# A change to a kernel

A Trainium2 kernel in raw Bass. Each change is traced through the code before it is run; then its result is given, and at the end why.

## The inputs

From the reference program:

~~~python
kernel_name = 'mk_flamingo_gated_d1_seqx_r2_12b81b'
~~~

The reference program's inputs, by name, type and shape:

~~~text
x: float32 [16, 512, 512]
ctx_2048: float32 [16, 512, 1024]
itok_Bx1_68_817: int32 [16, 1]
g_xattn: float32 [1]
g_ffn: float32 [1]
L0_xattn_b: float32 [512]
L0_ffn_w1: float32 [8, 512, 256]
L0_ffn_b1: float32 [8, 256]
L0_ffn_w2: float32 [8, 256, 512]
L0_ffn_b2: float32 [8, 512]
L0_ffn_centroids: float32 [8, 512]
L0_ffn_w_route: float32 [8, 512]
~~~

## The kernel

This version passes the check below. Parts that the changes do not touch are left out, as marked.

~~~python
from contextlib import ExitStack
import concourse.bass as bass
from concourse import mybir
F32 = mybir.dt.float32
F32R = mybir.dt.float32r
I32 = mybir.dt.int32
BF16 = mybir.dt.bfloat16
ALU = mybir.AluOpType
ACT = mybir.ActivationFunctionType
AX = mybir.AxisListType
P = 128
HG = 4
STEPS_IN_BODY = 8
LN_EPS = 1e-5
NORM_EPS = 1e-12
MASK = -1e12
ROUND = float(3 << 22)
RSQRT_BITS = float(0x5F3759DF)
FAR = float(1 << 20)
BEYOND = float(1 << 16)
class Step:
    def __init__(self, rnd, l, groups):
        self.rnd, self.l, self.groups = rnd, l, groups
    def on(self, off):
        return self.rnd is not None or 0 <= self.l + off < self.groups
    def count(self, per, off, k):
        v = per * (self.l + off) + k
        return v if self.rnd is None else self.rnd * (per * STEPS_IN_BODY) + v
    def batch(self, per, off, k):
        v = per * ((self.l + off) // 4) + k
        return v if self.rnd is None else self.rnd * (per * STEPS_IN_BODY // 4) + v
    def pair(self, per, off, k):
        v = per * ((self.l + off) // 2) + k
        return v if self.rnd is None else self.rnd * (per * STEPS_IN_BODY // 2) + v
    def bpair(self, per, off, k):
        v = per * ((self.l + off) // 8) + k
        return v if self.rnd is None else self.rnd * (per * STEPS_IN_BODY // 8) + v
    def g(self, off=0):
        return (self.l + off) % 4
class Block:
    def __init__(self, rnd, h):
        self.rnd, self.h, self.first = rnd, h, rnd is None
# ... lines 43 to 46 left out
    def par(self, off=0):
        return off % 2 if self.first else (1 - self.h + off) % 2
    def pair(self, per, k, off=0):
        return per * (off // 2 + k) if self.first else self.rnd * per + per * ((self.h - 1 + off) // 2 + k)
    def block(self, off):
        return off if self.first else self.rnd * 2 + (self.h - 1 + off)
    def steps(self, per, off, k):
        return per * off + k if self.first else self.rnd * (2 * per) + (per * (self.h - 1 + off) + k)
TURNS = [("TQ", 3), ("XT", -5), ("MT", 1), ("TK", 3), ("DT", -1), ("OT", -1), ("LG", -5)]
FIRST, LAST = -8, 7
RSQRT_STEPS = 13
def rsqrt(dve, y, t, v, done, at, first=0, last=RSQRT_STEPS):
    for k in range(first, last):
        if k == 0:
            dve.tensor_scalar(y.bitcast(I32), v.bitcast(I32), -0.5, RSQRT_BITS, ALU.mult, ALU.add).then_inc(done, 1)
            continue
        dve.wait_ge(done, at(k))
        if k % 4 == 1:
            dve.tensor_tensor(t, y, y, ALU.mult).then_inc(done, 1)
        elif k % 4 == 2:
            dve.tensor_tensor(t, t, v, ALU.mult).then_inc(done, 1)
        elif k % 4 == 3:
            dve.tensor_scalar(t, t, -0.5, 1.5, ALU.mult, ALU.add).then_inc(done, 1)
        else:
            dve.tensor_tensor(y, y, t, ALU.mult).then_inc(done, 1)
def turn_table(groups):
    table, k = {}, 0
    for n in range(FIRST, groups + LAST):
        for name, off in TURNS:
            if 0 <= n + off < groups:
                table[(n, name)] = k
                k += 1
    return table
def flamingo_kernel(nc, x, ctx_in, lens, g_xattn, g_ffn, b_in, w1, b1, w2, b2, cent, w_route, out):
    B, S, D = x.shape
    E, _, DE = w1.shape
    H = 16
    DH = D // H
    NG = H // HG
    NT = S // P
    G = B * NG
    TOK = B * S
    KD = D // P
    KE = DE // P
    TILES = TOK // P
    BLK = 512
    GATED = D + E
    EMPTY = 4
    BLOCKS = P + EMPTY
    assert NG == 4 and NT == 4 and S == 512 and D == 512 and B % 2 == 0 and E == 8 and DH == 32
    LN1 = RSQRT_STEPS + 10
    LN2 = RSQRT_STEPS + 10
    turns = turn_table(G)
    per_round = len(TURNS) * STEPS_IN_BODY
    x_d = x.rearrange("b (i p) d -> b p i d", p=P)
# ... lines 102 to 104 left out
    xn_d = nc.dram_tensor("xn_rows", (TOK, GATED), F32).ap()
    nowhere_d = nc.dram_tensor("nowhere_rows", (P, 2), I32).ap()
    bm_d = nc.dram_tensor("bias_mask_rows", (B, 2, S), F32).ap()
    outer = ExitStack()
    with outer:
        def keep(name, shape, dt=F32):
            return outer.enter_context(nc.sbuf_tensor(name, shape, dt))
        def sem(name):
            return outer.enter_context(nc.semaphore(name))
        ident = keep("ident", [P, P])
# ... lines 115 to 123 left out
        before = keep("before_tile", [TILES + 1, E])
# ... lines 125 to 143 left out
        with ExitStack() as ctx:
            def sb(name, shape, dt=F32):
                return ctx.enter_context(nc.sbuf_tensor(name, shape, dt))
            def ps(name, shape):
                return ctx.enter_context(nc.psum_tensor(name, shape, F32))
# ... lines 149 to 158 left out
            xres = sb("xres", [P, 2, NT, D])
# ... lines 160 to 162 left out
            rank_t = sumT[:, 0, :].rearrange("p (e t) -> p e t", e=E)
            spread = sumT[:, 1, 0:2 * P].rearrange("p (a q) -> p a q", a=2)
            rsum = sb("rsum", [P, NT, HG])
            scaled = sb("scaled", [P, NT, P])
            xn2 = sb("xn2", [P, 2, D])
            xT = sb("xT", [P, KD, P])
            st6 = sb("st6", [P, NT, 6])
            mv = sb("mv", [P, NT, 2])
            mean = sb("mean", [P, 2, NT])
            varx = sb("varx", [P, NT])
            varx2 = sb("varx2", [P, NT])
            rstd = sb("rstd", [P, 2, NT])
            mx = sb("mx", [P, NT, HG])
            nm = sb("nm", [P, NT, 2, HG], F32R)
            mT = sb("mT", [2 * HG, S], F32R)
            tanh_a = sb("tanh_a", [P, 1])
            tanh_f = sb("tanh_f", [P, 1])
            live = sb("live", [P, B])
            routeT = sb("routeT", [P, KD, 2 * E])
            st6b = sb("st6b", [P, NT, NG, 6])
            mvb = sb("mvb", [P, NT, 2])
            rsb = sb("rsb", [P, 2 * NT])
            rst = sb("rst", [P, 2 * NT])
            varb = sb("varb", [P, 2 * NT])
            nrm = sb("nrm", [P, 3, NT])
# ... lines 188 to 198 left out
            with (nc.sbuf_tensor("len_i", [P, B], I32) as len_i,
                  nc.sbuf_tensor("len_f", [P, B], F32) as len_f,
                  nc.sbuf_tensor("len_c", [B, 2], I32) as len_c,
                  nc.sbuf_tensor("len_cf", [B, 2], F32) as len_cf,
                  nc.sbuf_tensor("pos4_i", [P, BLK // P], I32) as pos4_i,
                  nc.sbuf_tensor("gates_in", [P, 2], F32) as gates_in,
                  nc.sbuf_tensor("cn", [E, 3], F32) as cn):
# ... lines 206 to 221 left out
                    def _(sp):
                        sp.dma_start(len_i[:, :], lens.rearrange("b a -> a b").to_broadcast([P, B])).then_inc(s_load, 16)
                        sp.dma_start(len_c[:, 0:1], lens).then_inc(s_load, 16)
                        sp.dma_start(b_row, b_in.rearrange("(a s) -> a s", a=1).to_broadcast([B, S])).then_inc(s_load, 16)
                        sp.dma_start(gates_in[:, 0:1], g_xattn.rearrange("(a s) -> a s", a=1).to_broadcast([P, 1])).then_inc(s_load, 16)
                        sp.dma_start(gates_in[:, 1:2], g_ffn.rearrange("(a s) -> a s", a=1).to_broadcast([P, 1])).then_inc(s_load, 16)
                        sp.dma_start(cen, cent).then_inc(s_load, 16)
                        sp.dma_start(wro, w_route).then_inc(s_load, 16)
                        sp.wait_ge(s_dve, 13)
                        sp.dma_start(bm_d, b_split[:, :, :].bitcast(F32)).then_inc(s_put, 16)
                        sp.wait_ge(s_put, 16)
# ... lines 233 to 294 left out
                    def _(act):
                        act.wait_ge(s_load, 16 * 7)
                        act.activation(tanh_a[:, :], gates_in[:, 0:1], ACT.Tanh).then_inc(s_act, 1)
                        act.activation(tanh_f[:, :], gates_in[:, 1:2], ACT.Tanh).then_inc(s_act, 1)
                    @block.tensor
                    def _(pe):
                        pe.wait_ge(s_load, 16 * 7)
                        pe.wait_ge(s_pool, 9)
                        pe.wait_ge(s_dve, 14 + RSQRT_STEPS)
                        for k in range(KD):
                            pe.transpose(psT[0][:, 2 * E * k:2 * E * k + E], cen2[:, k * P:(k + 1) * P], ident[0:E, 0:E])
                            last = pe.transpose(psT[0][:, 2 * E * k + E:2 * E * k + 2 * E], wro[:, k * P:(k + 1) * P],
                                                ident[0:E, 0:E])
                        last.then_inc(s_pe, 1)
# ... lines 309 to 318 left out
            s_exp = sem("probs_ready")
            s_pv = sem("pv_done")
            s_out = sem("attention_copied")
            s_rsum = sem("sums_inverted")
            s_x1a = sem("x1_columns")
            s_m = sem("max_logits_ready")
            s_mx = sem("maxima_taken")
            s_nm = sem("neg_max_split")
# ... lines 327 to 340 left out
            def turn_of(st, name, off=0):
                if st.rnd is None:
                    k = turns[(st.l + off, name)]
                    return k % 2, k // 2
                k = turns[(STEPS_IN_BODY + st.l + off, name)]
                return k % 2, st.rnd * (per_round // 2) + (k // 2 - per_round // 2)
            def put_turn(eng, st, name):
                i, before = turn_of(st, name)
                eng.wait_ge(s_took[i], before)
                return psT[i], s_turn[i]
            def take_turn(eng, st, name):
                i, before = turn_of(st, name)
                eng.wait_ge(s_turn[i], before + 1)
                return psT[i], s_took[i]
            def all_steps(eng, step):
                for n in range(FIRST, 8):
                    step(Step(None, n, G))
                with eng.Fori(1, G // STEPS_IN_BODY - 1) as rnd:
                    for l in range(STEPS_IN_BODY):
                        step(Step(rnd, l, G))
                for n in range(G - STEPS_IN_BODY, G + LAST):
                    step(Step(None, n, G))
# ... lines 363 to 365 left out
            ROUTE = 10
            TABLE_SPREAD = 22
            block = ctx.enter_context(nc.Block())
            @block.sync
            def _(sp):
                def place_rows(stack, side, g, part, src):
                    sp.dma_start(stack[DH * part:DH * (part + 1), g, :, :].bitcast(F32),
                                 src[:, side, :].bitcast(F32)).then_inc(s_stk[side], 16)
                def step(st):
                    if st.g() == 0:
                        par = (st.l // 4) % 2
                        if st.on(8):
                            if st.rnd is not None or st.l >= 0:
                                sp.wait_ge(s_xg, st.batch(1, 0, 1))
                                sp.wait_ge(s_kg, st.batch(1, 0, 1))
                            b = st.batch(1, 8, 0)
                            sp.dma_start(xin[:, par, :, :], x_d[bass.ds(b, 1)].rearrange("a p i d -> p (a i) d")).then_inc(s_x[par], 16)
                            sp.dma_start(kin[:, par, :, :], c_d[bass.ds(b, 1), :, :, 0:D].rearrange("a p i d -> p (a i) d")).then_inc(s_k[par], 16)
                        if st.on(0):
                            if st.rnd is not None or st.l >= 8:
                                sp.wait_ge(s_x1[par], st.bpair(16, 0, 0))
                                sp.wait_ge(s_xn2, st.count(1, -4, 0))
                            b = st.batch(1, 0, 0)
                            sp.dma_start(xres[:, par, :, :], x_d[bass.ds(b, 1)].rearrange("a p i d -> p (a i) d")).then_inc(s_res[par], 16)
                    if st.g() == 1 and st.on(4):
                        par = (st.l // 4 + 1) % 2
                        if st.rnd is not None or st.l >= 4:
                            sp.wait_ge(s_pv, st.batch(32, 0, 0))
                        b = st.batch(1, 4, 0)
                        sp.dma_start(vin[:, par, :, :], c_d[bass.ds(b, 1), :, :, D:2 * D].rearrange("a p i d -> p (a i) d")).then_inc(s_v[par], 16)
                    if st.on(3):
                        g = st.g(3)
# ... lines 398 to 411 left out
                    if st.on(3):
# ... lines 413 to 418 left out
                        place_rows(stA, 1, g, 2, turnedH)
                        sp.wait_ge(s_lo, st.count(2, 3, 2))
                        place_rows(stA, 1, g, 1, turnedL)
                    if st.g() == 1 and st.on(-5):
                        par = (st.l // 4 + 1) % 2
                        sp.wait_ge(s_x1a, st.batch(4, -4, 4))
                        b = st.batch(1, -4, 0)
                        sp.dma_start(out_d[bass.ds(b, 1)].rearrange("a p i d -> p (a i) d"), xres[:, par, :, :]).then_inc(s_x1[par], 16)
                    if st.on(-4):
                        sp.wait_ge(s_xn2, st.count(1, -4, 1))
                        t = st.count(1, -4, 0)
                        sp.dma_start(xn_d.rearrange("(t p) d -> t p d", p=P)[bass.ds(t, 1), :, 0:D].rearrange("a p d -> (a p) d"),
                                     xn2[:, st.l % 2, :]).then_inc(s_xns[st.l % 2], 16)
                    if st.g() == 2 and st.on(-7):
                        par = ((st.l - 7) // 4) % 2
                        sp.wait_ge(s_route, st.batch(ROUTE, -7, ROUTE))
                        b = st.batch(1, -7, 0)
                        sp.dma_start(xn_d.rearrange("(b i p) d -> b p i d", i=NT, p=P)[bass.ds(b, 1), :, :, D:GATED].rearrange("a p i d -> p (a i) d"),
# ... lines 437 to 455 left out
            def _(pool):
                def step(st):
                    if st.on(3):
                        for side, name in ((0, "TQ"), (1, "TK")):
                            i, before = turn_of(st, name)
                            pool.wait_ge(s_full, st.count(2, 3, side + 1))
                            pool.wait_ge(s_took[i], before + 1)
                            pool.tensor_tensor(turnedL[:, side, :], turned[:, side, :], turnedH[:, side, :].bitcast(F32),
                                               ALU.subtract).then_inc(s_lo, 1)
                    if st.g() == 0 and st.on(4):
                        kpar = ((st.l + 4) // 4) % 2
                        if st.on(3):
                            i, before = turn_of(st, "TK")
                            pool.wait_ge(s_turn[i], before + 1)
                        pool.wait_ge(s_k[kpar], st.bpair(16, 4, 16))
                        pool.tensor_tensor(hold[:, 6 + kpar:7 + kpar], ones[:, 0:1], ones[:, 0:1], ALU.add)
                        pool.tensor_copy(kg[:, :, :].rearrange("p i (g c h) -> p (i g) h c", g=NG, h=HG),
                                         kin[:, kpar, :, :].rearrange("p i (g h c) -> p (i g) h c", g=NG, h=HG)).then_inc(s_kg, 1)
                all_steps(pool, step)
            @block.scalar
            def _(act):
                def evac_turned(st, side):
                    if st.rnd is not None or st.l + 3 >= 1:
                        act.wait_ge(s_stk[side], st.count(48, 3, 0))
                    bank, took = take_turn(act, st, "TK" if side else "TQ")
                    act.activation(turned[:, side, :], bank[:, :], ACT.Copy).then_inc(s_full, 1)
                    act.activation(turnedH[:, side, :], bank[:, :], ACT.Copy).then_inc(took, 1)
                def step(st):
                    for s in range(16):
                        u, j = s // 4, s % 4
                        if st.on(0):
                            if j == 0 and (u >= 2 or st.rnd is not None or st.l >= 1):
                                act.wait_ge(s_pv, st.count(8, 0, 2 * u - 2))
                            act.wait_ge(s_qk, st.count(16, 0, s + 1))
                            act.activation(prob[:, u % 2, j, :], psS[j % 2][:, :], ACT.Exp).then_inc(s_exp, 1)
                        if s in (0, 4) and st.on(3):
                            evac_turned(st, s // 4)
                        if s == 1 and st.on(-5):
                            bank, took = take_turn(act, st, "XT")
                            act.activation(xT[:, :, :].rearrange("p k t -> p (k t)"), bank[:, :], ACT.Copy).then_inc(took, 1)
                        if s == 3 and st.on(1):
                            if st.rnd is not None or st.l >= 0:
                                act.wait_ge(s_md[st.l % 2], st.pair(32, 0, 32))
                            bank, took = take_turn(act, st, "MT")
                            act.activation(mT[:, :], bank[0:2 * HG, :], ACT.Copy).then_inc(took, 1)
                        if s in (2, 4) and st.on(-1):
                            name, dst, src, done = ("DT", sumT, psD, 7) if s == 2 else ("OT", attT, psO, 8)
                            act.wait_ge(s_pv, st.count(8, -1, done))
                            if st.rnd is not None or st.l - 1 >= 2:
                                b, before = turn_of(st, name, -2)
                                act.wait_ge(s_turn[b], before + 1)
                            act.activation(dst[:, (st.l + 1) % 2, :], src[:, :], ACT.Copy).then_inc(s_out, 1)
                        if s == 10 and st.g() == 1 and st.on(-6):
                            act.wait_ge(s_route, st.batch(ROUTE, -6, 6))
                            act.activation(expo[:, :, :], shifted[:, :, :], ACT.Exp).then_inc(s_gexp, 1)
                all_steps(act, step)
                act.wait_ge(t_dve, 2)
                act.activation(ranks[0:TILES, 0:4, 0:P - 1], psM[1][0:TILES, :].rearrange("p (e t) -> p e t", e=4)[:, :, 0:P - 1],
                               ACT.Copy).then_inc(t_act, 1)
                act.wait_ge(t_dve, 3)
                act.activation(ranks[0:TILES, 4:E, 0:P - 1], psS[0][0:TILES, :].rearrange("p (e t) -> p e t", e=4)[:, :, 0:P - 1],
                               ACT.Copy).then_inc(t_act, 1)
            @block.tensor
            def _(pe):
# ... lines 520 to 548 left out
                def step(st):
                    for s in range(16):
# ... lines 551 to 573 left out
                                pv(st, -1, NT - 1, j == 3)
                        if s in (0, 4) and st.on(3):
                            turn_rows(st, s // 4)
                        if s == 1 and st.on(-5):
                            pe.wait_ge(s_xn2, st.count(1, -5, 1))
                            bank, done = put_turn(pe, st, "XT")
                            for k in range(KD):
                                last = pe.transpose(bank[:, k * P:(k + 1) * P], xn2[:, (st.l + 1) % 2, k * P:(k + 1) * P], ident[:, :])
                            last.then_inc(done, 1)
                        if s == 3 and st.on(1):
                            pe.wait_ge(s_nm, st.count(2, 1, 2))
                            bank, done = put_turn(pe, st, "MT")
                            for i in range(NT):
# ... lines 587 to 589 left out
                        if s in (5, 7) and st.on(-1):
                            name, src = ("DT", sumT) if s == 5 else ("OT", attT)
                            pe.wait_ge(s_out, st.count(2, -1, 1 if s == 5 else 2))
                            bank, done = put_turn(pe, st, name)
                            for i in range(NT):
                                last = pe.transpose(bank[:, i * P:(i + 1) * P], src[:, (st.l + 1) % 2, i * P:(i + 1) * P], ident[:, :])
                            last.then_inc(done, 1)
                        if s == 9 and st.on(-5):
                            b, before = turn_of(st, "XT")
                            pe.wait_ge(s_took[b], before + 1)
                            bank, done = put_turn(pe, st, "LG")
                            for k in range(KD):
                                last = pe.matmul(bank[:, 0:2 * E], xT[:, k, :], routeT[:, k, :], start=(k == 0), stop=(k == KD - 1))
                            last.then_inc(done, 1)
                all_steps(pe, step)
                pe.wait_ge(s_mx, 16 * G)
# ... lines 606 to 625 left out
            def _(dve):
                def column_stats(st):
                    g, par = st.g(-1), ((st.l - 1) // 4) % 2
                    dve.wait_ge(s_x1a, st.count(1, -1, 1))
                    for i in range(NT):
                        dve.bn_stats(st6b[:, i, g, :], xres[:, par, i, g * P:(g + 1) * P]).then_inc(s_cols, 1)
                def ln2(st, s):
                    c = lambda k: st.batch(LN2, -4, k)
                    if s == 11:
                        dve.wait_ge(s_cols, st.count(4, -1, 4))
                        dve.memset(hold[:, 0:1], 0.0)
                        for i in range(NT):
                            dve.bn_aggr(mvb[:, i, :], st6b[:, i, :, :]).then_inc(s_ln2, 1)
                        dve.wait_ge(s_ln2, c(4))
                        dve.tensor_scalar(varb[:, 0:NT], mvb[:, :, 1], LN_EPS, None, ALU.add).then_inc(s_ln2, 1)
                        dve.tensor_copy(varb[:, NT:2 * NT], mvb[:, :, 1]).then_inc(s_ln2, 1)
                    if s == 12:
                        dve.wait_ge(s_ln2, c(6))
                    if 12 <= s <= 15:
                        rsqrt(dve, rsb[:, :], rst[:, :], varb[:, :], s_ln2, lambda k: c(6 + k),
                              (0, 4, 7, 10)[s - 12], (4, 7, 10, RSQRT_STEPS)[s - 12])
                    if s == 16:
                        dve.wait_ge(s_ln2, c(6 + RSQRT_STEPS))
                        dve.tensor_tensor(nrm[:, 0, :], varb[:, NT:2 * NT], rsb[:, NT:2 * NT], ALU.mult).then_inc(s_ln2, 1)
                        dve.wait_ge(s_ln2, c(LN2 - 3))
                        dve.tensor_tensor(nrm[:, 1, :], nrm[:, 0, :], rsb[:, 0:NT], ALU.mult).then_inc(s_ln2, 1)
                        dve.wait_ge(s_ln2, c(LN2 - 2))
                        dve.tensor_scalar(nrm[:, 1, :], nrm[:, 1, :], float(D) ** 0.5, NORM_EPS, ALU.mult, ALU.max).then_inc(s_ln2, 1)
                        dve.wait_ge(s_ln2, c(LN2 - 1))
                        dve.reciprocal(nrm[:, 2, :], nrm[:, 1, :]).then_inc(s_ln2, 1)
                def normalise(st):
                    i, par = st.g(), ((st.l + 4) // 4) % 2
                    dve.wait_ge(s_ln2, st.batch(LN2, -4, LN2))
                    if st.rnd is not None or st.l - 4 >= 2:
                        dve.wait_ge(s_xns[st.l % 2], st.pair(16, -4, 0))
                    dve.tensor_scalar(xn2[:, st.l % 2, :], xres[:, par, i, :], mvb[:, i, 0:1], rsb[:, i:i + 1],
                                      ALU.subtract, ALU.mult).then_inc(s_xn2, 1)
                def route_logit(st, s):
                    i = st.g(-5)
                    if s == 10:
                        bank, took = take_turn(dve, st, "LG")
                        dve.tensor_copy(lg[:, :], bank[:, 0:2 * E]).then_inc(took, 1)
                    if s == 11:
                        dve.wait_ge(s_ln2, st.batch(LN2, -5, LN2))
                        b, before_lg = turn_of(st, "LG")
                        dve.wait_ge(s_took[b], before_lg + 1)
                        dve.scalar_tensor_tensor(out=logit[:, i, :], in0=lg[:, 0:E], scalar=nrm[:, 2, i:i + 1], in1=lg[:, E:2 * E],
                                                 op0=ALU.mult, op1=ALU.add).then_inc(s_logit, 1)
                def route(st, s):
                    par = ((st.l - 6) // 4) % 2
# ... lines 676 to 706 left out
                def stats(st, i):
                    par = (st.l // 4) % 2
                    if i == 0:
                        dve.wait_ge(s_x[par], st.bpair(16, 8, 16))
                    dve.bn_stats(st6[:, i, :], xin[:, par, i, :]).then_inc(s_stat, 1)
                    dve.wait_ge(s_stat, st.batch(LN1, 8, 2 * i + 1))
                    dve.memset(hold[:, 2:3], 0.0)
                    dve.bn_aggr(mv[:, i, :], st6[:, i, :]).then_inc(s_stat, 1)
                def scale(st, s):
                    par = (st.l // 4) % 2
                    c = lambda k: st.batch(LN1, 8, k)
                    if s == 0:
                        dve.wait_ge(s_stat, c(8))
                        dve.tensor_copy(mean[:, par, :], mv[:, :, 0])
                        dve.tensor_scalar(varx[:, :], mv[:, :, 1], LN_EPS, None, ALU.add).then_inc(s_stat, 1)
                    if s == 1:
                        dve.wait_ge(s_stat, c(9))
                    if 1 <= s <= RSQRT_STEPS:
                        rsqrt(dve, rstd[:, par, :], varx2[:, :], varx[:, :], s_stat, lambda k: c(9 + k), s - 1, s)
                    if s == 14:
                        dve.wait_ge(s_stat, c(9 + RSQRT_STEPS))
                        dve.tensor_scalar(rstd[:, par, :], rstd[:, par, :], live[:, bass.ds(st.batch(1, 8, 0), 1)],
                                          float(DH) ** -0.5, ALU.mult, ALU.mult).then_inc(s_stat, 1)
                def normalise_q(st, i):
                    par = ((st.l + 4) // 4) % 2
                    if i == 0:
                        dve.wait_ge(s_stat, st.batch(LN1, 4, LN1))
                        if st.on(3):
                            b, before = turn_of(st, "TQ")
                            dve.wait_ge(s_turn[b], before + 1)
                    ins = dve.tensor_scalar(xg[:, i, :].rearrange("p (g c h) -> p g h c", g=NG, h=HG),
                                            xin[:, par, i, :].rearrange("p (g h c) -> p g h c", g=NG, h=HG),
                                            mean[:, par, i:i + 1], rstd[:, par, i:i + 1], ALU.subtract, ALU.mult)
                    if i == NT - 1:
                        ins.then_inc(s_xg, 1)
                def step(st):
                    for s in range(16):
                        if st.on(2):
                            if s == 0 and (st.rnd is not None or st.l + 2 >= 1):
                                dve.wait_ge(s_nm, st.count(2, 2, 0))
                            dve.wait_ge(s_m, st.count(16, 2, s + 1))
                            dve.tensor_reduce(mx[:, s // 4, s % 4:s % 4 + 1], psM[s % 2][:, :], AX.X, ALU.max).then_inc(s_mx, 1)
                        if st.g() == 0 and 1 <= s <= 4 and st.on(4):
                            normalise_q(st, s - 1)
                        if s in (5, 6, 12, 13, 14, 15) and st.g() == 1 and st.on(-6):
                            route(st, s)
                        if s == 5 and st.on(-1):
                            bank, took = take_turn(dve, st, "DT")
                            sums = bank[:, :].rearrange("p (i h c) -> p i h c", i=NT, h=HG)[:, :, :, 0]
                            dve.reciprocal(rsum[:, :, :], sums).then_inc(took, 1)
                        if s == 6 and st.on(-1):
                            b, before = turn_of(st, "DT")
                            dve.wait_ge(s_took[b], before + 1)
                            dve.tensor_scalar(rsum[:, :, :], rsum[:, :, :], tanh_a[:, 0:1], None, ALU.mult).then_inc(s_rsum, 1)
                        if s == 7 and st.on(-1):
                            dve.wait_ge(s_rsum, st.count(1, -1, 1))
                            bank, took = take_turn(dve, st, "OT")
                            each = rsum[:, :, :].rearrange("p i (h a) -> p (i h) a", a=1).to_broadcast([P, NT * HG, DH])
                            dve.tensor_tensor(scaled[:, :, :].rearrange("p i (h c) -> p (i h) c", h=HG),
                                              bank[:, :].rearrange("p (h c) -> p h c", c=DH), each, ALU.mult).then_inc(took, 1)
                        if s == 8 and st.on(-1):
                            g, par = st.g(-1), ((st.l - 1) // 4) % 2
                            if g == 0:
                                dve.wait_ge(s_res[par], st.bpair(16, -1, 16))
                            b, before = turn_of(st, "OT")
                            dve.wait_ge(s_took[b], before + 1)
                            dst = xres[:, par, :, g * P:(g + 1) * P]
                            dve.tensor_tensor(dst, dst, scaled[:, :, :], ALU.add).then_inc(s_x1a, 1)
                        if 10 <= s <= 11 and st.on(-5):
                            route_logit(st, s)
                        if s == 9 and st.on(-1):
                            column_stats(st)
                        if s >= 11 and st.g() == 0 and st.on(-4):
                            ln2(st, s)
                        if st.g() in (1, 2) and s in (6, 11) and st.on(8 - st.g()):
                            stats(st, 2 * (st.g() - 1) + s // 11)
                        if st.g() == 3 and s <= 14 and st.on(5):
                            scale(st, s)
                    if st.on(-4):
                        if st.g() == 0:
                            ln2(st, 16)
                        normalise(st)
                    if st.on(2):
                        dve.wait_ge(s_mx, st.count(16, 2, 16))
                        if st.rnd is not None or st.l + 2 >= 1:
                            b, before = turn_of(st, "MT")
                            dve.wait_ge(s_turn[b], before + 1)
                        dve.tensor_scalar(nm[:, :, 0, :], mx[:, :, :], -1.0, None, ALU.mult).then_inc(s_nm, 1)
                        dve.wait_ge(s_nm, st.count(2, 2, 1))
# ... lines 796 to 838 left out
        with ExitStack() as ctx:
            def sb(name, shape, dt=F32):
                return ctx.enter_context(nc.sbuf_tensor(name, shape, dt))
            def ps(name, shape):
                return ctx.enter_context(nc.psum_tensor(name, shape, F32))
            NS = BLK // P
# ... lines 845 to 891 left out
                def _(sp):
                    for start_of, count in adds:
                        sp.sem_inc(start_of, count)
# ... lines 895 to 907 left out
            USES = KD + 1
            USE = list(range(USES))
# ... lines 910 to 1120 left out
_INS = ['x', 'ctx_2048', 'itok_Bx1_68_817', 'g_xattn', 'g_ffn', 'L0_xattn_b', 'L0_ffn_w1', 'L0_ffn_b1',
        'L0_ffn_w2', 'L0_ffn_b2', 'L0_ffn_centroids', 'L0_ffn_w_route']
def kernel(**inputs):
# ... lines 1124 to 1129 left out
    for name in _INS:
        a = _np.ascontiguousarray(inputs[name])
        arrays[f"in_{name}_dram"] = a
        args.append(nc.dram_tensor(f"in_{name}_dram", a.shape, _mybir.dt.from_np(a.dtype), kind="ExternalInput").ap())
    shape = inputs['x'].shape
    args.append(nc.dram_tensor("out_0_dram", shape, _mybir.dt.float32, kind="ExternalOutput").ap())
# ... lines 1136 to 1139 left out
~~~

## The check

Each version is built for the chip and then run in the instruction-level simulator with its race detector on. The run must end, and the outputs must be finite and agree with the reference within bounds. A version can fail by a data race, a semaphore race, a deadlock, NaN or inf, wrong values, a read of memory that it has not written, or a refusal by the build. The simulator fills memory that was never written with NaN and refuses most reads of bytes that still belong to an earlier tile.

## Change 1, to the kernel above

~~~diff
--- before.py
+++ after.py
@@ -52,7 +52,7 @@
         return off if self.first else self.rnd * 2 + (self.h - 1 + off)
     def steps(self, per, off, k):
         return per * off + k if self.first else self.rnd * (2 * per) + (per * (self.h - 1 + off) + k)
-TURNS = [("TQ", 3), ("XT", -5), ("MT", 1), ("TK", 3), ("DT", -1), ("OT", -1), ("LG", -5)]
+TURNS = [("TQ", 3), ("MT", 1), ("TK", 3), ("DT", -1), ("OT", -1), ("XT", -5), ("LG", -5)]
 FIRST, LAST = -8, 7
 RSQRT_STEPS = 13
 def rsqrt(dve, y, t, v, done, at, first=0, last=RSQRT_STEPS):
@@ -94,8 +94,9 @@
     EMPTY = 4
     BLOCKS = P + EMPTY
     assert NG == 4 and NT == 4 and S == 512 and D == 512 and B % 2 == 0 and E == 8 and DH == 32
-    LN1 = RSQRT_STEPS + 10
-    LN2 = RSQRT_STEPS + 10
+    LN1 = RSQRT_STEPS + 11
+    LN2 = RSQRT_STEPS + 11
+    ROW_READY = RSQRT_STEPS + 7
     turns = turn_table(G)
     per_round = len(TURNS) * STEPS_IN_BODY
     x_d = x.rearrange("b (i p) d -> b p i d", p=P)
@@ -163,7 +164,6 @@
             rank_t = sumT[:, 0, :].rearrange("p (e t) -> p e t", e=E)
             spread = sumT[:, 1, 0:2 * P].rearrange("p (a q) -> p a q", a=2)
             rsum = sb("rsum", [P, NT, HG])
-            scaled = sb("scaled", [P, NT, P])
             xn2 = sb("xn2", [P, 2, D])
             xT = sb("xT", [P, KD, P])
             st6 = sb("st6", [P, NT, 6])
@@ -172,6 +172,7 @@
             varx = sb("varx", [P, NT])
             varx2 = sb("varx2", [P, NT])
             rstd = sb("rstd", [P, 2, NT])
+            shift = sb("q_shift", [P, 2, NT])
             mx = sb("mx", [P, NT, HG])
             nm = sb("nm", [P, NT, 2, HG], F32R)
             mT = sb("mT", [2 * HG, S], F32R)
@@ -181,6 +182,7 @@
             routeT = sb("routeT", [P, KD, 2 * E])
             st6b = sb("st6b", [P, NT, NG, 6])
             mvb = sb("mvb", [P, NT, 2])
+            shift2 = sb("row_shift", [P, NT])
             rsb = sb("rsb", [P, 2 * NT])
             rst = sb("rst", [P, 2 * NT])
             varb = sb("varb", [P, 2 * NT])
@@ -319,8 +321,7 @@
             s_exp = sem("probs_ready")
             s_pv = sem("pv_done")
             s_out = sem("attention_copied")
-            s_rsum = sem("sums_inverted")
-            s_x1a = sem("x1_columns")
+            s_scaled = sem("attention_scaled")
             s_m = sem("max_logits_ready")
             s_mx = sem("maxima_taken")
             s_nm = sem("neg_max_split")
@@ -381,12 +382,6 @@
                             b = st.batch(1, 8, 0)
                             sp.dma_start(xin[:, par, :, :], x_d[bass.ds(b, 1)].rearrange("a p i d -> p (a i) d")).then_inc(s_x[par], 16)
                             sp.dma_start(kin[:, par, :, :], c_d[bass.ds(b, 1), :, :, 0:D].rearrange("a p i d -> p (a i) d")).then_inc(s_k[par], 16)
-                        if st.on(0):
-                            if st.rnd is not None or st.l >= 8:
-                                sp.wait_ge(s_x1[par], st.bpair(16, 0, 0))
-                                sp.wait_ge(s_xn2, st.count(1, -4, 0))
-                            b = st.batch(1, 0, 0)
-                            sp.dma_start(xres[:, par, :, :], x_d[bass.ds(b, 1)].rearrange("a p i d -> p (a i) d")).then_inc(s_res[par], 16)
                     if st.g() == 1 and st.on(4):
                         par = (st.l // 4 + 1) % 2
                         if st.rnd is not None or st.l >= 4:
@@ -421,14 +416,22 @@
                         place_rows(stA, 1, g, 1, turnedL)
                     if st.g() == 1 and st.on(-5):
                         par = (st.l // 4 + 1) % 2
-                        sp.wait_ge(s_x1a, st.batch(4, -4, 4))
+                        i, before = turn_of(st, "OT", -1)
+                        sp.wait_ge(s_took[i], before + 1)
                         b = st.batch(1, -4, 0)
                         sp.dma_start(out_d[bass.ds(b, 1)].rearrange("a p i d -> p (a i) d"), xres[:, par, :, :]).then_inc(s_x1[par], 16)
-                    if st.on(-4):
-                        sp.wait_ge(s_xn2, st.count(1, -4, 1))
-                        t = st.count(1, -4, 0)
+                    if st.on(-5):
+                        sp.wait_ge(s_xn2, st.count(1, -5, 1))
+                        t, half = st.count(1, -5, 0), (st.l + 1) % 2
                         sp.dma_start(xn_d.rearrange("(t p) d -> t p d", p=P)[bass.ds(t, 1), :, 0:D].rearrange("a p d -> (a p) d"),
-                                     xn2[:, st.l % 2, :]).then_inc(s_xns[st.l % 2], 16)
+                                     xn2[:, half, :]).then_inc(s_xns[half], 16)
+                    if st.g() == 0 and st.on(0):
+                        par = (st.l // 4) % 2
+                        if st.rnd is not None or st.l >= 8:
+                            sp.wait_ge(s_x1[par], st.bpair(16, 0, 0))
+                            sp.wait_ge(s_xn2, st.count(1, -4, 0))
+                        b = st.batch(1, 0, 0)
+                        sp.dma_start(xres[:, par, :, :], x_d[bass.ds(b, 1)].rearrange("a p i d -> p (a i) d")).then_inc(s_res[par], 16)
                     if st.g() == 2 and st.on(-7):
                         par = ((st.l - 7) // 4) % 2
                         sp.wait_ge(s_route, st.batch(ROUTE, -7, ROUTE))
@@ -474,6 +477,25 @@
                 all_steps(pool, step)
             @block.scalar
             def _(act):
+                def normalise(st):
+                    i, par, half = st.g(-5), ((st.l + 3) // 4) % 2, (st.l + 1) % 2
+                    act.wait_ge(s_ln2, st.batch(LN2, -5, ROW_READY))
+                    if st.rnd is not None or st.l - 5 >= 2:
+                        act.wait_ge(s_xns[half], st.pair(16, -5, 0))
+                    act.activation(xn2[:, half, :], xres[:, par, i, :], ACT.Identity, bias=shift2[:, i:i + 1],
+                                   scale=rsb[:, i:i + 1]).then_inc(s_xn2, 1)
+                def normalise_q(st, i):
+                    par = ((st.l + 4) // 4) % 2
+                    if i == 0:
+                        act.wait_ge(s_stat, st.batch(LN1, 4, LN1))
+                        if st.on(3):
+                            b, before = turn_of(st, "TQ")
+                            act.wait_ge(s_turn[b], before + 1)
+                    ins = act.activation(xg[:, i, :].rearrange("p (g c h) -> p g h c", g=NG, h=HG),
+                                         xin[:, par, i, :].rearrange("p (g h c) -> p g h c", g=NG, h=HG),
+                                         ACT.Identity, bias=shift[:, par, i:i + 1], scale=rstd[:, par, i:i + 1])
+                    if i == NT - 1:
+                        ins.then_inc(s_xg, 1)
                 def evac_turned(st, side):
                     if st.rnd is not None or st.l + 3 >= 1:
                         act.wait_ge(s_stk[side], st.count(48, 3, 0))
@@ -490,9 +512,6 @@
                             act.activation(prob[:, u % 2, j, :], psS[j % 2][:, :], ACT.Exp).then_inc(s_exp, 1)
                         if s in (0, 4) and st.on(3):
                             evac_turned(st, s // 4)
-                        if s == 1 and st.on(-5):
-                            bank, took = take_turn(act, st, "XT")
-                            act.activation(xT[:, :, :].rearrange("p k t -> p (k t)"), bank[:, :], ACT.Copy).then_inc(took, 1)
                         if s == 3 and st.on(1):
                             if st.rnd is not None or st.l >= 0:
                                 act.wait_ge(s_md[st.l % 2], st.pair(32, 0, 32))
@@ -505,6 +524,13 @@
                                 b, before = turn_of(st, name, -2)
                                 act.wait_ge(s_turn[b], before + 1)
                             act.activation(dst[:, (st.l + 1) % 2, :], src[:, :], ACT.Copy).then_inc(s_out, 1)
+                        if s == 8 and st.on(-5):
+                            normalise(st)
+                        if s == 11 and st.on(-5):
+                            bank, took = take_turn(act, st, "XT")
+                            act.activation(xT[:, :, :].rearrange("p k t -> p (k t)"), bank[:, :], ACT.Copy).then_inc(took, 1)
+                        if st.g() == 0 and s in (7, 9, 12, 14) and st.on(4):
+                            normalise_q(st, (7, 9, 12, 14).index(s))
                         if s == 10 and st.g() == 1 and st.on(-6):
                             act.wait_ge(s_route, st.batch(ROUTE, -6, 6))
                             act.activation(expo[:, :, :], shifted[:, :, :], ACT.Exp).then_inc(s_gexp, 1)
@@ -574,12 +600,6 @@
                                 pv(st, -1, NT - 1, j == 3)
                         if s in (0, 4) and st.on(3):
                             turn_rows(st, s // 4)
-                        if s == 1 and st.on(-5):
-                            pe.wait_ge(s_xn2, st.count(1, -5, 1))
-                            bank, done = put_turn(pe, st, "XT")
-                            for k in range(KD):
-                                last = pe.transpose(bank[:, k * P:(k + 1) * P], xn2[:, (st.l + 1) % 2, k * P:(k + 1) * P], ident[:, :])
-                            last.then_inc(done, 1)
                         if s == 3 and st.on(1):
                             pe.wait_ge(s_nm, st.count(2, 1, 2))
                             bank, done = put_turn(pe, st, "MT")
@@ -594,7 +614,13 @@
                             for i in range(NT):
                                 last = pe.transpose(bank[:, i * P:(i + 1) * P], src[:, (st.l + 1) % 2, i * P:(i + 1) * P], ident[:, :])
                             last.then_inc(done, 1)
-                        if s == 9 and st.on(-5):
+                        if s == 10 and st.on(-5):
+                            pe.wait_ge(s_xn2, st.count(1, -5, 1))
+                            bank, done = put_turn(pe, st, "XT")
+                            for k in range(KD):
+                                last = pe.transpose(bank[:, k * P:(k + 1) * P], xn2[:, (st.l + 1) % 2, k * P:(k + 1) * P], ident[:, :])
+                            last.then_inc(done, 1)
+                        if s == 14 and st.on(-5):
                             b, before = turn_of(st, "XT")
                             pe.wait_ge(s_took[b], before + 1)
                             bank, done = put_turn(pe, st, "LG")
@@ -626,48 +652,52 @@
             def _(dve):
                 def column_stats(st):
                     g, par = st.g(-1), ((st.l - 1) // 4) % 2
-                    dve.wait_ge(s_x1a, st.count(1, -1, 1))
+                    b, before = turn_of(st, "OT")
+                    dve.wait_ge(s_took[b], before + 1)
                     for i in range(NT):
                         dve.bn_stats(st6b[:, i, g, :], xres[:, par, i, g * P:(g + 1) * P]).then_inc(s_cols, 1)
-                def ln2(st, s):
+                def row_stats(st, s):
                     c = lambda k: st.batch(LN2, -4, k)
-                    if s == 11:
+                    if s == 14:
                         dve.wait_ge(s_cols, st.count(4, -1, 4))
+                        if st.rnd is not None or st.l - 4 >= 4:
+                            dve.wait_ge(s_xn2, st.count(1, -4, 0))
                         dve.memset(hold[:, 0:1], 0.0)
                         for i in range(NT):
                             dve.bn_aggr(mvb[:, i, :], st6b[:, i, :, :]).then_inc(s_ln2, 1)
+                    if s == 15:
                         dve.wait_ge(s_ln2, c(4))
                         dve.tensor_scalar(varb[:, 0:NT], mvb[:, :, 1], LN_EPS, None, ALU.add).then_inc(s_ln2, 1)
                         dve.tensor_copy(varb[:, NT:2 * NT], mvb[:, :, 1]).then_inc(s_ln2, 1)
-                    if s == 12:
+                def row_scale(st, k):
+                    c = lambda k: st.batch(LN2, -5, k)
+                    if k == 0:
                         dve.wait_ge(s_ln2, c(6))
-                    if 12 <= s <= 15:
-                        rsqrt(dve, rsb[:, :], rst[:, :], varb[:, :], s_ln2, lambda k: c(6 + k),
-                              (0, 4, 7, 10)[s - 12], (4, 7, 10, RSQRT_STEPS)[s - 12])
-                    if s == 16:
-                        dve.wait_ge(s_ln2, c(6 + RSQRT_STEPS))
+                    if k < RSQRT_STEPS:
+                        rsqrt(dve, rsb[:, :], rst[:, :], varb[:, :], s_ln2, lambda k: c(6 + k), k, k + 1)
+                        return
+                    dve.wait_ge(s_ln2, c(6 + k))
+                    if k == RSQRT_STEPS:
+                        dve.scalar_tensor_tensor(out=shift2[:, :], in0=mvb[:, :, 0], scalar=-1.0, in1=rsb[:, 0:NT],
+                                                 op0=ALU.mult, op1=ALU.mult).then_inc(s_ln2, 1)
+                    elif k == RSQRT_STEPS + 1:
                         dve.tensor_tensor(nrm[:, 0, :], varb[:, NT:2 * NT], rsb[:, NT:2 * NT], ALU.mult).then_inc(s_ln2, 1)
-                        dve.wait_ge(s_ln2, c(LN2 - 3))
+                    elif k == RSQRT_STEPS + 2:
                         dve.tensor_tensor(nrm[:, 1, :], nrm[:, 0, :], rsb[:, 0:NT], ALU.mult).then_inc(s_ln2, 1)
-                        dve.wait_ge(s_ln2, c(LN2 - 2))
+                    elif k == RSQRT_STEPS + 3:
                         dve.tensor_scalar(nrm[:, 1, :], nrm[:, 1, :], float(D) ** 0.5, NORM_EPS, ALU.mult, ALU.max).then_inc(s_ln2, 1)
-                        dve.wait_ge(s_ln2, c(LN2 - 1))
+                    else:
                         dve.reciprocal(nrm[:, 2, :], nrm[:, 1, :]).then_inc(s_ln2, 1)
-                def normalise(st):
-                    i, par = st.g(), ((st.l + 4) // 4) % 2
-                    dve.wait_ge(s_ln2, st.batch(LN2, -4, LN2))
-                    if st.rnd is not None or st.l - 4 >= 2:
-                        dve.wait_ge(s_xns[st.l % 2], st.pair(16, -4, 0))
-                    dve.tensor_scalar(xn2[:, st.l % 2, :], xres[:, par, i, :], mvb[:, i, 0:1], rsb[:, i:i + 1],
-                                      ALU.subtract, ALU.mult).then_inc(s_xn2, 1)
                 def route_logit(st, s):
-                    i = st.g(-5)
-                    if s == 10:
+                    if s == 15:
+                        if st.rnd is not None or st.l - 5 >= 1:
+                            dve.wait_ge(s_logit, st.count(1, -5, 0))
                         bank, took = take_turn(dve, st, "LG")
                         dve.tensor_copy(lg[:, :], bank[:, 0:2 * E]).then_inc(took, 1)
-                    if s == 11:
-                        dve.wait_ge(s_ln2, st.batch(LN2, -5, LN2))
-                        b, before_lg = turn_of(st, "LG")
+                    if s == 0:
+                        i = st.g(-6)
+                        dve.wait_ge(s_ln2, st.batch(LN2, -6, LN2))
+                        b, before_lg = turn_of(st, "LG", -1)
                         dve.wait_ge(s_took[b], before_lg + 1)
                         dve.scalar_tensor_tensor(out=logit[:, i, :], in0=lg[:, 0:E], scalar=nrm[:, 2, i:i + 1], in1=lg[:, E:2 * E],
                                                  op0=ALU.mult, op1=ALU.add).then_inc(s_logit, 1)
@@ -709,6 +739,7 @@
                     if i == 0:
                         dve.wait_ge(s_x[par], st.bpair(16, 8, 16))
                     dve.bn_stats(st6[:, i, :], xin[:, par, i, :]).then_inc(s_stat, 1)
+                def aggregate(st, i):
                     dve.wait_ge(s_stat, st.batch(LN1, 8, 2 * i + 1))
                     dve.memset(hold[:, 2:3], 0.0)
                     dve.bn_aggr(mv[:, i, :], st6[:, i, :]).then_inc(s_stat, 1)
@@ -727,65 +758,59 @@
                         dve.wait_ge(s_stat, c(9 + RSQRT_STEPS))
                         dve.tensor_scalar(rstd[:, par, :], rstd[:, par, :], live[:, bass.ds(st.batch(1, 8, 0), 1)],
                                           float(DH) ** -0.5, ALU.mult, ALU.mult).then_inc(s_stat, 1)
-                def normalise_q(st, i):
-                    par = ((st.l + 4) // 4) % 2
-                    if i == 0:
-                        dve.wait_ge(s_stat, st.batch(LN1, 4, LN1))
-                        if st.on(3):
-                            b, before = turn_of(st, "TQ")
-                            dve.wait_ge(s_turn[b], before + 1)
-                    ins = dve.tensor_scalar(xg[:, i, :].rearrange("p (g c h) -> p g h c", g=NG, h=HG),
-                                            xin[:, par, i, :].rearrange("p (g h c) -> p g h c", g=NG, h=HG),
-                                            mean[:, par, i:i + 1], rstd[:, par, i:i + 1], ALU.subtract, ALU.mult)
-                    if i == NT - 1:
-                        ins.then_inc(s_xg, 1)
+                    if s == 15:
+                        dve.wait_ge(s_stat, c(10 + RSQRT_STEPS))
+                        dve.scalar_tensor_tensor(out=shift[:, par, :], in0=mean[:, par, :], scalar=-1.0, in1=rstd[:, par, :],
+                                                 op0=ALU.mult, op1=ALU.mult).then_inc(s_stat, 1)
                 def step(st):
                     for s in range(16):
+                        if st.g() == 1 and s <= 8 and st.on(-5):
+                            row_scale(st, 2 * s)
+                        if st.g() == 3 and 5 <= s <= 12 and st.on(5):
+                            scale(st, 2 * (s - 5))
                         if st.on(2):
                             if s == 0 and (st.rnd is not None or st.l + 2 >= 1):
                                 dve.wait_ge(s_nm, st.count(2, 2, 0))
                             dve.wait_ge(s_m, st.count(16, 2, s + 1))
                             dve.tensor_reduce(mx[:, s // 4, s % 4:s % 4 + 1], psM[s % 2][:, :], AX.X, ALU.max).then_inc(s_mx, 1)
-                        if st.g() == 0 and 1 <= s <= 4 and st.on(4):
-                            normalise_q(st, s - 1)
+                        if s == 0 and st.on(-6):
+                            route_logit(st, s)
+                        if st.g() == 1 and s <= 8 and st.on(-5):
+                            row_scale(st, 2 * s + 1)
+                        if st.g() == 3 and 5 <= s <= 12 and st.on(5):
+                            scale(st, 2 * (s - 5) + 1)
                         if s in (5, 6, 12, 13, 14, 15) and st.g() == 1 and st.on(-6):
                             route(st, s)
                         if s == 5 and st.on(-1):
                             bank, took = take_turn(dve, st, "DT")
                             sums = bank[:, :].rearrange("p (i h c) -> p i h c", i=NT, h=HG)[:, :, :, 0]
                             dve.reciprocal(rsum[:, :, :], sums).then_inc(took, 1)
-                        if s == 6 and st.on(-1):
+                        if s == 7 and st.on(-1):
                             b, before = turn_of(st, "DT")
                             dve.wait_ge(s_took[b], before + 1)
-                            dve.tensor_scalar(rsum[:, :, :], rsum[:, :, :], tanh_a[:, 0:1], None, ALU.mult).then_inc(s_rsum, 1)
-                        if s == 7 and st.on(-1):
-                            dve.wait_ge(s_rsum, st.count(1, -1, 1))
                             bank, took = take_turn(dve, st, "OT")
                             each = rsum[:, :, :].rearrange("p i (h a) -> p (i h) a", a=1).to_broadcast([P, NT * HG, DH])
-                            dve.tensor_tensor(scaled[:, :, :].rearrange("p i (h c) -> p (i h) c", h=HG),
-                                              bank[:, :].rearrange("p (h c) -> p h c", c=DH), each, ALU.mult).then_inc(took, 1)
+                            heads = bank[:, :].rearrange("p (h c) -> p h c", c=DH)
+                            dve.tensor_tensor(heads, heads, each, ALU.mult).then_inc(s_scaled, 1)
                         if s == 8 and st.on(-1):
                             g, par = st.g(-1), ((st.l - 1) // 4) % 2
                             if g == 0:
                                 dve.wait_ge(s_res[par], st.bpair(16, -1, 16))
-                            b, before = turn_of(st, "OT")
-                            dve.wait_ge(s_took[b], before + 1)
+                            dve.wait_ge(s_scaled, st.count(1, -1, 1))
+                            bank, took = take_turn(dve, st, "OT")
                             dst = xres[:, par, :, g * P:(g + 1) * P]
-                            dve.tensor_tensor(dst, dst, scaled[:, :, :], ALU.add).then_inc(s_x1a, 1)
-                        if 10 <= s <= 11 and st.on(-5):
-                            route_logit(st, s)
+                            dve.scalar_tensor_tensor(out=dst, in0=bank[:, :].rearrange("p (i c) -> p i c", i=NT), scalar=tanh_a[:, 0:1],
+                                                     in1=dst, op0=ALU.mult, op1=ALU.add).then_inc(took, 1)
                         if s == 9 and st.on(-1):
                             column_stats(st)
-                        if s >= 11 and st.g() == 0 and st.on(-4):
-                            ln2(st, s)
-                        if st.g() in (1, 2) and s in (6, 11) and st.on(8 - st.g()):
-                            stats(st, 2 * (st.g() - 1) + s // 11)
-                        if st.g() == 3 and s <= 14 and st.on(5):
-                            scale(st, s)
-                    if st.on(-4):
-                        if st.g() == 0:
-                            ln2(st, 16)
-                        normalise(st)
+                        if s == 15 and st.on(-5):
+                            route_logit(st, s)
+                        if s >= 14 and st.g() == 0 and st.on(-4):
+                            row_stats(st, s)
+                        if st.g() in (2, 3) and s in (0, 3) and st.on(8 - st.g()):
+                            stats(st, 2 * (st.g() - 2) + s // 3)
+                        if st.g() in (2, 3) and s in (1, 4) and st.on(8 - st.g()):
+                            aggregate(st, 2 * (st.g() - 2) + s // 4)
                     if st.on(2):
                         dve.wait_ge(s_mx, st.count(16, 2, 16))
                         if st.rnd is not None or st.l + 2 >= 1:
~~~

### Trace

1. Hunks in order.
 - `TURNS`: XT moves from second to sixth.
 - `LN1`, `LN2` become 24; `ROW_READY` is 20.
 - `scaled` goes; `q_shift` and `row_shift` arrive (a few dozen bytes, against 2 KiB freed).
 - `s_rsum` and `s_x1a` go; `s_scaled` arrives.
 - SP: the xres load moves to after the xn store; out waits on OT's `s_took`; the xn store moves to off -5.
 - ACT: gains `normalise` (s=8) and `normalise_q` (s=7,9,12,14); the XT copy moves to s=11.
 - PE: XT moves to s=10, LG to s=14.
 - DVE: `ln2` splits into `row_stats`/`row_scale`; `stats` splits off `aggregate`; the residual add is fused from PSUM; logits move to s=15 and the next step's s=0.

2. Does the turn table match the PE's issue order? The PE puts TQ s=0, MT 3, TK 4, DT 5, OT 7, XT 10, LG 14, which is the new order. Banks alternate a,b,a,b,a,b,a; seven is odd, so the next step begins on b. XT on b waits for DT's take (DVE s=5). LG on a waits for OT's take (DVE s=8). Next TQ waits for XT's take (ACT s=11). Next MT waits for LG's (DVE s=15). Per round 56 is even, so `k % 2` holds inside the loop. Each put waits for the earlier take on its bank, so takes on one `s_took[i]` are serial even across ACT and DVE.

3. New offsets in the table. `turn_of(st, "LG", -1)` runs when on(-6): first l=6, key (5, LG), group 0; last l=G+5, key (G+4, LG), group G-1. In the loop with l=0 the key is (7, LG), present. SP's `turn_of(st, "OT", -1)`: l=5 gives (4, OT), group 3; l=G+1 gives (G, OT), group G-1. All exist.

4. Query statistics counts. Steps 4m+2 and 4m+3 run `stats` at s=0,3 and `aggregate` at s=1,4, i = 0..3, alternating increments to 8. `aggregate` waits for 2i+1. `scale` runs k=0..15 over s=5..12 in order: 9 after k=0, 22 after thirteen rsqrt steps, 23 after the live factor, 24 after `shift`. That equals LN1. First trip l=-6: `batch` (2)//4=0, par 0, loaded at l=-8. Shift waits for c(23), so rstd is final, and `mean` was written earlier on the same queue, before a later DVE completion already waited for.

5. `normalise_q` on ACT. At l=4m it waits `st.batch(LN1, 4, LN1)`, batch m+1, whose scale ran at step 4m-1. x*rstd - mean*rstd is the old expression. Can DVE overwrite rstd, mean or shift of that parity while ACT reads? Batch m+2 is scaled at step 4m+3; its xin load waits `s_xg` ≥ m+1, incremented by batch m's last ACT read, and DVE's `stats` waits on that load. Ordered. xg WAR: the `s_turn` wait for TQ of the same step covers the last group's read. The next TQ is a step later, after s=14. `turn_rows` is left out in part; its wait on `s_xg` is not printed.

6. Row statistics counts. Step 4m, s=14: four aggregates; s=15: two more, total 6. Step 4m+1: k=0..17 over s=0..8. Rsqrt takes it to 19, `shift2` to 20 = ROW_READY, then four nrm operations to 24 = LN2. `batch(LN2, -4)` at 4m and `batch(LN2, -5)` at 4m+1 both give m-1. End: l=G and l=G+1 are both on.

7. Do mvb, rsb or shift2 get overwritten under ACT? `row_stats` waits `s_xn2` ≥ l-4 from l=8. At l=8 that is 4, all of batch 0, whose last row is normalised at step 8, s=8. Rsqrt and shift2 writes come later on DVE. Closed.

8. xn2. ACT `normalise` at l writes half (l+1)%2 for group l-5 and waits 16*((l-5)//2) stores of that half. The PE's read of group l-7 is covered because ACT itself took XT at step l-2, s=11. xT: ACT's copy waits for XT, which follows the previous LG on the PE, and the Trainium skill (TensorE) states that matmuls start and complete in program order.

9. xres. The load at l=8 waits out of batch 0 (`s_x1` 16) and `s_xn2` ≥ 4. Column reads precede through `s_cols`, `s_ln2` and `s_xn2`. The removed `s_x1a` wait covered the add; OT's `took` is now incremented by that add, so out and `column_stats` remain ordered. The load's new place on SP comes after that step's `place_rows`, and the add needs it only at step 9, s=8.

10. Fused residual. `heads` is written in PSUM as fp32 from one PSUM input and SBUF `each`; the next instruction has PSUM `bank`, SBUF `tanh_a`, SBUF `dst`. The Trainium skill (PSUM) allows one PSUM tensor input per VectorE instruction and 4-byte writes, so both are legal. `rsum` is complete through DT's `took`; the bank result through `s_scaled` count l. Value: out/sum*tanh + x, in the same (i h) c layout. OT's bank is not released between the two.

11. Logits. The lg copy at s=15 waits `s_logit` ≥ l-5, met by this step's s=0 for group l-6. The s=0 read waits LG's take of the previous step and LN2 of its batch: group 4m-4 at step 4m+2, after step 4m+1 finished nrm. Group 4m-1 reads at step 4m+5 s=0, before that step's k=14. The last logit of a batch now lands at s=0 of the step whose s=5 starts `route`; at the end that is G+5, inside LAST. The body of `route` is left out.

12. Deadlock. ACT s=8 needs DVE s=6 (k=13), which needs PE through s=6. PE s=10 needs ACT s=8; ACT s=11 needs PE s=10; PE s=14 needs ACT s=11; DVE s=15 needs PE s=14. Every wait points to an earlier place in the step. SP's wait for `s_xn2` follows its `place_rows`, so ACT's `s_stk` waits at the next step are already fed. DVE s=14 waits ACT s=8. No cycle appears, though the PE's logits and pv lines are partly unprinted.

13. ACT operands: `bias` and `scale` are `[P,1]` SBUF fp32, legal pointer operands. Does Identity force a table the sets lack? The Trainium skill (ScalarE) puts copy and identity in every set, so Exp's set serves.

14. Removed names `scaled`, `s_rsum`, `s_x1a`: no printed remaining line uses them; unprinted lines cannot be checked.

15. Weighing: no fault follows from the printed lines. The riskiest new access is ACT reading rsb and shift2 while DVE prepares the next batch, closed by `dve.wait_ge(s_xn2, st.count(1, -4, 0))` before the aggregates. The forecast is a pass, with a remainder for the unprinted rank and tail code.

Verdict before the run: it passes the check (chance of passing: 82 in 100).

### Result

The version passed the check. It also gave the right result on a Trainium2 chip.

## Why change 1 passed

A near version deadlocked:

~~~text
DeadlockException: Deadlock detected!
simulate(): machine quiescent with 25 timeline(s) still parked — deadlock:
  core 0 I-1228: parked on SemWait { wait: SyncWait { sync_type: semaphore, id: 135, ant_name: Some("ln1_stats"), wait_mode: sem_ge_imm, wait_value: Some(24), wait_reg: None }, receive_overhead_ns: 8 }
  core 0 I-194: parked on SemWait { wait: SyncWait { sync_type: semaphore, id: 150, ant_name: Some("turn_taken0"), wait_mode: sem_ge_imm, wait_value: Some(1), wait_reg: None }, receive_overhead_ns: 0 }
[cut]
~~~

From that version to this one:

~~~diff
--- before.py
+++ after.py
@@ -767,6 +767,6 @@
                         if st.g() == 1 and s <= 8 and st.on(-5):
                             row_scale(st, 2 * s)
-                        if st.g() == 3 and s <= 7 and st.on(5):
-                            scale(st, 2 * s)
+                        if st.g() == 3 and 5 <= s <= 12 and st.on(5):
+                            scale(st, 2 * (s - 5))
                         if st.on(2):
                             if s == 0 and (st.rnd is not None or st.l + 2 >= 1):
@@ -778,6 +778,6 @@
                         if st.g() == 1 and s <= 8 and st.on(-5):
                             row_scale(st, 2 * s + 1)
-                        if st.g() == 3 and s <= 7 and st.on(5):
-                            scale(st, 2 * s + 1)
+                        if st.g() == 3 and 5 <= s <= 12 and st.on(5):
+                            scale(st, 2 * (s - 5) + 1)
                         if s in (5, 6, 12, 13, 14, 15) and st.g() == 1 and st.on(-6):
                             route(st, s)
@@ -808,8 +808,8 @@
                         if s >= 14 and st.g() == 0 and st.on(-4):
                             row_stats(st, s)
-                        if st.g() in (2, 3) and s in (6, 11) and st.on(8 - st.g()):
-                            stats(st, 2 * (st.g() - 2) + s // 11)
-                        if st.g() in (2, 3) and s in (7, 12) and st.on(8 - st.g()):
-                            aggregate(st, 2 * (st.g() - 2) + s // 12)
+                        if st.g() in (2, 3) and s in (0, 3) and st.on(8 - st.g()):
+                            stats(st, 2 * (st.g() - 2) + s // 3)
+                        if st.g() in (2, 3) and s in (1, 4) and st.on(8 - st.g()):
+                            aggregate(st, 2 * (st.g() - 2) + s // 4)
                     if st.on(2):
                         dve.wait_ge(s_mx, st.count(16, 2, 16))
~~~

The easiest place to break is DVE's query statistics, because collection and use now share a step. The change moves `stats` from `st.g() in (1, 2)` to `(2, 3)`, while `scale` stays at `st.g() == 3`. `scale`'s first act is `dve.wait_ge(s_stat, c(8))`, and all eight increments come from DVE itself. The positions keep it right: `stats` at s=0,3, `aggregate` at s=1,4, then `5 <= s <= 12` for `scale`. The eighth increment is issued at s=4, before the wait at s=5. The old kernel was protected because its last statistics ran one step earlier, at g 2.

The near version started `scale` at s=0 but ran g 3's `stats` at s=6,11 and `aggregate` at s=7,12. On the first trip, l=-5, only the four increments of l=-6 exist. DVE therefore stops on 8, with the remaining four behind that wait in its own stream.

The message's `ln1_stats` wait for 24 is likely ACT's first `normalise_q`, `st.batch(LN1, 4, LN1)` at l=-4. The `turn_taken0` wait for 1 is likely a follower that needs the first TQ to be taken; the printed lines do not name its engine, and Pool would stop earlier, at its `s_full` wait. DVE's own wait is not among the printed lines. The rule comes from the code: a wait ahead of its only increments on one in-order stream never ends.

The trace in hindsight. The forecast was right. Step 4 decided it: it placed `stats` at s=0,3, `aggregate` at s=1,4 and sixteen `scale` calls over s=5..12, which puts count 8 before its wait. It did not single out that same-step order as the risk; step 12's cycle check leaves it to "Every wait points to an earlier place in the step". Step 15 named ACT's reads of `rsb` and `shift2` as riskiest instead, and step 7 closes those correctly. The counts 22, 23 and 24, and 19, 20 and 24, recount. Steps 5, 11, 12, 14 and 15 left doubts on unprinted lines of `turn_rows`, `route`, the PE and the tail; the pass settles these for this run.

To carry over. When producers on an in-order engine stream move a step later, into the step of a consumer on that stream, check in first-trip program order that every increment the consumer waits for is issued before the wait.
